# A change to a kernel

A Trainium2 kernel in raw Bass. Each change is traced through the code before it is run; then its result is given, and at the end why.

## The inputs

From the reference program:

~~~python
kernel_name = 'mk_xattn_ffn_d1_seqx_r2_e02f20'
~~~

The reference program's inputs, by name, type and shape:

~~~text
x: float32 [4, 1024, 1024]
ctx_512: float32 [4, 1024, 256]
L0_xattn_W0: float32 [8, 256, 128]
L0_xattn_a_self0: float32 [8, 128]
L0_xattn_a_neigh0: float32 [8, 128]
L0_xattn_b0: float32 [8, 128]
L0_xattn_W1: float32 [8, 1024, 128]
L0_xattn_a_self1: float32 [8, 128]
L0_xattn_a_neigh1: float32 [8, 128]
L0_xattn_b1: float32 [8, 128]
L0_ffn_Wr: float32 [1024, 1]
L0_ffn_br: float32 [1]
L0_ffn_W1: float32 [1024, 4096]
L0_ffn_b1: float32 [4096]
L0_ffn_W2: float32 [4096, 1024]
L0_ffn_b2: float32 [1024]
~~~

## The kernel

This version passes the check below. Parts that the changes do not touch are left out, as marked.

~~~python
from contextlib import ExitStack
import concourse.bass as bass
from concourse import mybir
F32 = mybir.dt.float32
F32R = mybir.dt.float32r
I32 = mybir.dt.int32
U32 = mybir.dt.uint32
ALU = mybir.AluOpType
ACT = mybir.ActivationFunctionType
AX = mybir.AxisListType
P = 128
B, N, D = 4, 1024, 1024
FI = 256
H, FO = 8, 128
FF = 4096
TOP = N // 8
NT = N // P
KI = FI // P
KD = D // P
HALF = 512
NV = 5
GROUP = 256
GT = GROUP // P
CAP = N // 2
CT = CAP // P
NQ = CAP // GROUP
# ... lines 27 to 29 left out
FG = 4
# ... lines 31 to 44 left out
        self.sem, self.base, self.n, self.loops = sem, 0, 0, []
    def inc(self, instruction):
        self.n += 1
        return instruction.then_inc(self.sem, 1)
    def value(self):
        return self.base + self.n
# ... lines 51 to 66 left out
    k.ident = sb("ident", [P, P])
    k.ones = sb("ones", [P, P])
# ... lines 69 to 96 left out
def make_ending(nc, sb, big, late, sem, k, a, out, rows_of, ps):
# ... lines 98 to 101 left out
    s.bn = sb("bn", [P, 2, 2, 6])
# ... lines 103 to 105 left out
    s.rstd = sb("rstd", [P, NT])
    s.tmp = sb("tmp", [P, NT])
    s.scale = sb("scale", [P, NT])
# ... lines 109 to 113 left out
    s.chosen = sb("chosen", [P, B * NV])
    s.token = sb("token", [P, B, 2], U32)
    s.weight = sb("weight", [P, B])
    with ExitStack() as place:
        s.w2s = [late(place, "fw2_hi", [P, FG, D], F32R), late(place, "fw2_lo", [P, FG, D], F32R)]
# ... lines 119 to 130 stand in the diff
    s.diag_made = sem("diag_made")
    s.spread = sem("spread")
    s.onehot_made = sem("onehot_made")
    s.picked = sem("picked")
    s.v = Count(sem("dve_step"))
    def done(ins):
        s.v.inc(ins)
        nc.vector.wait_ge(s.v.sem, s.v.value())
    s.done = done
    def sp_consts(e):
        e.dma_start(s.wr[:], a.wr.to_broadcast([P, D])).then_inc(s.consts_in, 16)
        e.dma_start(s.br[:], a.br.rearrange("(a o) -> a o", a=1).to_broadcast([P, 1])).then_inc(s.consts_in, 16)
    s.sp_consts = sp_consts
    def dve_consts(e):
        e.wait_ge(s.consts_in, 32)
        done(e.reduce_sum(s.wr_sum[:], s.wr[:], axis=AX.X))
        done(e.memset(s.ranks[:], 0.0))
    s.dve_consts = dve_consts
    def sp_x(e, b, first=False):
# ... lines 150 to 172 stand in the diff
    def dve_norm(e, b):
        mean = s.stats[:, :, 0]
        done(e.tensor_scalar(s.var[:], s.stats[:, :, 1], EPS, None, ALU.add))
        rsqrt(e, done, s.var[:], s.rstd[:], s.tmp[:])
        done(e.tensor_scalar(s.scale[:], s.rstd[:], 1.0, None, ALU.add))
# ... lines 178 to 185 left out
        s.v.inc(e.tensor_copy(s.values[:, :, 3], mean))
        s.v.inc(e.tensor_copy(s.values[:, :, 4], s.rstd[:]))
        e.wait_ge(s.v.sem, s.v.value())
        for t in range(NT):
            e.tensor_scalar(s.diag[:, t], k.ident[:], s.values[:, t, 1:2], None, ALU.mult).then_inc(s.diag_made, 1)
# ... lines 191 to 202 stand in the diff
        for t in range(NT):
            ins = e.matmul(spread_ps[:, t * P:(t + 1) * P], k.ones[:], s.diag[:, t], start=True, stop=True)
        ins.then_inc(s.spread, 1)
    s.pe_spread = pe_spread
    def dve_rank(e, b, t):
        if t == 0:
            e.wait_ge(s.spread, b + 1)
        own, at = s.values[:, t, 1:2], t * P
        if t:
            s.v.inc(e.tensor_scalar(counted[:, 0:at], spread_ps[:, 0:at], own, 0.0, ALU.is_ge, ALU.add,
                                    accum_out=s.ranks[:, t, 0:1]))
        s.v.inc(e.tensor_scalar(counted[:, at:], spread_ps[:, at:], own, 0.0, ALU.is_gt, ALU.add,
                                accum_out=s.ranks[:, t, 1:2]))
        done(e.scalar_tensor_tensor(out=s.same[:], in0=spread_ps[:, at:at + P], scalar=own, in1=k.below[:],
                                    op0=ALU.is_equal, op1=ALU.mult, accum_out=s.ranks[:, t, 2:3]))
# ... lines 218 to 224 left out
    def pe_pick(e, b):
        e.wait_ge(s.onehot_made, b * NT + NT)
        for t in range(NT):
            ins = e.matmul(pick_ps, s.diag[:, t], s.values[:, t], start=(t == 0), stop=(t == NT - 1))
        ins.then_inc(s.picked, 1)
# ... lines 230 to 235 left out
def make_ffn(nc, big, sem, k, s, a, out, rows_of, ps):
    f = Names()
    NTOK = B * TOP
    NO = 2 * B
    NGRP = NF // FG
# ... lines 241 to 259 stand in the diff
    w1_hi, w1_lo, w2_hi, w2_lo = sem("w1_hi"), sem("w1_lo"), sem("w2_hi"), sem("w2_lo")
    up_made, gelu, hid_hi, hid_lo = sem("up_made"), sem("gelu"), sem("hid_hi"), sem("hid_lo")
    down_made, added, row_made = sem("down_made"), sem("added"), sem("row_made")
    scattered, bias_in, tok_made = sem("scattered"), sem("bias_in"), sem("tok_made")
# ... lines 264 to 278 stand in the diff
                if not first:
                    e.wait_ge(w1_hi, c - FG + 1)
                    e.wait_ge(w1_lo, c - FG + 1)
                e.dma_start(w1[:, j], w1_src[:, :, bass.ds(c * P, P)]).then_inc(w1_in[j], 16)
                if not first:
                    e.wait_ge(w2_hi, c - FG + 1)
                    e.wait_ge(w2_lo, c - FG + 1)
# ... lines 286 to 341 stand in the diff
        e.wait_ge(wl_exp, 1)
        done(e.reciprocal(soft[:, 3:4], soft[:, 2:3]))
        e.tensor_scalar(wl[:], wl[:], soft[:, 3:4], None, ALU.mult).then_inc(wl_soft, 1)
# ... lines 345 to 347 left out
        e.wait_ge(fx_turned, NO)
        for b in range(B):
            v.inc(e.tensor_copy(acc[:, b], b2[:]))
        e.wait_ge(v.sem, v.value())
        def w2_low(c, j, i, first):
            e.wait_ge(w2_hi, c + 1)
            if not first:
                e.wait_ge(down_made, i * NO)
            e.tensor_tensor(w2s[1][:, j], w2[:, j], w2s[0][:, j].bitcast(F32), ALU.subtract).then_inc(w2_lo, 1)
        def turn(i, first=False, last=False):
            for j in range(FG):
                c = i * FG + j
                w2_low(c, j, i, first)
                if j < FG - 2:
                    w1_low(e, c + 2, j + 2, False)
                e.wait_ge(hid_hi, c + 1)
                if not first:
                    e.wait_ge(down_made, i * NO)
                e.tensor_tensor(hids[1][:, j], hid[:, j % 2], hids[0][:, j].bitcast(F32),
                                ALU.subtract).then_inc(hid_lo, 1)
            if not last:
                for j in range(2):
                    w1_low(e, (i + 1) * FG + j, j, False)
            for o in range(NO):
                b, h = o // 2, o % 2
                e.wait_ge(down_made, i * NO + o + 1)
                if not first:
                    e.wait_ge(added, (i - 1) * NO + o + 1)
                e.tensor_tensor(acc[:, b, h * HALF:(h + 1) * HALF], acc[:, b, h * HALF:(h + 1) * HALF],
                                ps[:, 2 + o % 2], ALU.add).then_inc(added, 1)
        turn(0, first=True)
        with e.Fori(1, NGRP - 1) as i:
            turn(i)
# ... lines 381 to 386 stand in the diff
    def act(e):
        def w1_high(i, j, first=False):
            e.wait_ge(w1_in[j], (i + 1) * 16)
            if not first:
                e.wait_ge(up_made, i * FG + j - 1)
# ... lines 392 to 402 stand in the diff
        e.wait_ge(s.base_out, B * NT * 16)
        def turn(i, first=False, last=False):
            for j in range(FG):
                c = i * FG + j
                e.wait_ge(w2_in[j], (i + 1) * 16)
                if not first:
                    e.wait_ge(down_made, i * NO)
                e.activation(w2s[0][:, j], w2[:, j], ACT.Copy).then_inc(w2_hi, 1)
                if j < FG - 2:
                    w1_high(i, j + 2)
                e.wait_ge(up_made, c + 1)
                if not (first and j < 2):
                    e.wait_ge(hid_lo, c - 1)
                e.activation(hid[:, j % 2], ps[:, j % 2], ACT.Gelu, bias=b1c(i, j)).then_inc(gelu, 1)
                e.wait_ge(gelu, c + 1)
                e.activation(hids[0][:, j], hid[:, j % 2], ACT.Copy).then_inc(hid_hi, 1)
            if not last:
                for j in range(2):
                    w1_high(i + 1, j)
        def b1c(i, j):
            return b1[:, i * FG + j:i * FG + j + 1] if isinstance(i, int) else b1[:, bass.ds(i * FG + j, 1)]
        turn(0, first=True)
        with e.Fori(1, NGRP - 1) as i:
            turn(i)
        turn(NGRP - 1, last=True)
    f.act = act
# ... lines 429 to 442 stand in the diff
        def turn(i, first):
            for j in range(FG):
                c = i * FG + j
                e.wait_ge(w1_lo, c + 1)
                if not (first and j < 2):
                    e.wait_ge(gelu, c - 1)
                for kk in range(KD):
                    for n, (w, x) in enumerate(PARTS):
                        ins = e.matmul(ps[:, j % 2], w1s[w][:, j % 2, kk], fxT[x][:, kk],
                                       start=(kk == 0 and n == 0), stop=(kk == KD - 1 and n == 2))
                ins.then_inc(up_made, 1)
            for o in range(NO):
                b, h = o // 2, o % 2
                if not (first and o < 2):
                    e.wait_ge(added, i * NO + o - 1)
                for j in range(FG):
                    if o == 0:
                        e.wait_ge(w2_lo, i * FG + j + 1)
                        e.wait_ge(hid_lo, i * FG + j + 1)
                    for n, (w, x) in enumerate(PARTS):
                        ins = e.matmul(ps[:, 2 + o % 2], hids[w][:, j, b * P:(b + 1) * P],
                                       w2s[x][:, j, h * HALF:(h + 1) * HALF],
                                       start=(j == 0 and n == 0), stop=(j == FG - 1 and n == 2))
                ins.then_inc(down_made, 1)
# ... lines 467 to 469 left out
def build_lead(nc, a, out, rows_dram, argmax_dram, place_dram, flag):
    LOAD_AT = {0: range(0, 4), 1: (4, 5), 2: (6, 7)}
    LEAD_AT = {S: (2 * S, 2 * S + 1) for S in range(NT // 2)}
    CHUNKS_G1 = {1: range(0, 3), 2: range(3, 6), 3: range(6, KD)}
    CHUNKS_NEXT_G0 = {6: range(KD)}
    ARGMAX_AT, LEADS_AT, ROWS_AT = 3, 4, 5
    TILE_AT = {4: range(0, 4), 5: range(4, NT)}
# ... lines 477 to 483 stand in the diff
        def maker(stack):
            return lambda name, shape, dt=F32: stack.enter_context(nc.sbuf_tensor(name, shape, dt))
        def late(stack, name, shape, dt):
            return stack.enter_context(nc.sbuf_tensor(name, shape, dt))
        ps = ctx.enter_context(nc.psum_tensor("ps", [P, 8, HALF], F32))
# ... lines 489 to 494 stand in the diff
        q = small("q", [P, 16])
        lead_sq = small("lead_sq", [P, NT])
        top = small("top", [P, NT, 8])
        top_at = small("top_at", [P, NT, 8], U32)
        argmax = small("argmax", [P, NT], U32)
# ... lines 500 to 517 left out
        def rows_of(b):
            return rows_dram[b], 0
        s = make_ending(nc, small, small, late, sem, k, a, out, rows_of, ps)
        v, done = s.v, s.done
# ... lines 522 to 528 stand in the diff
            cx = big("cx", [P, CT, FI])
            cs = big("cs", [P, 2 * FI])
            cxT = [big("cxT_hi", [P, KI, GROUP], F32R), big("cxT_lo", [P, KI, GROUP], F32R)]
            hT = [big("hT_hi", [P, 2, KD, GROUP], F32R), big("hT_lo", [P, 2, KD, GROUP], F32R)]
# ... lines 533 to 543 stand in the diff
        w0_hi, w0_lo, w1_hi, w1_lo = sem("lw0_hi"), sem("lw0_lo"), sem("lw1_hi"), sem("lw1_lo")
        b0_in, b1_in, b1_zero, b1_made = sem("b0_in"), sem("b1_in"), sem("b1_zero"), sem("b1_made")
        att_in = sem("att_in")
        cx_in, cx_turned, cx_hi, cx_lo = sem("cx_in"), sem("cx_turned"), sem("cx_hi"), sem("cx_lo")
        cs_in, cs_squared = sem("cs_in"), sem("cs_squared")
# ... lines 549 to 551 left out
        l0_made, l0_acts, h_sum, h_high, h_lo = (sem(x) for x in ("l0_made", "l0_acts", "h_sum", "h_high", "h_lo"))
        l1_made, l1_acts, y_made = sem("l1_made"), sem("l1_acts"), sem("y_made")
        y_out = [sem("y_out0"), sem("y_out1")]
        xa_in = [sem(f"xa_in{i}") for i in range(4)]
        xa_read, xa_squared, argmax_made, argmax_out = sem("xa_read"), sem("xa_squared"), sem("argmax_made"), sem("argmax_out")
        index_in, bound_made, bound_spread = sem("index_in"), sem("bound_made"), sem("bound_spread_made")
# ... lines 558 to 562 left out
        def pe_turn(e, b, gq, first=False):
# ... lines 564 to 567 left out
            for r in range(GT):
                for c in range(KI):
                    ins = e.transpose(ps[:, 4, (c * GT + r) * P:(c * GT + r + 1) * P],
                                      cx[:, gq * GT + r, c * P:(c + 1) * P], k.ident[:])
            ins.then_inc(cx_turned, 1)
        def act_turned(e, g, first=False):
            e.wait_ge(cx_turned, g + 1)
            if not first:
                e.wait_ge(l0_made, g * KD)
            e.activation(cxT[0][:], ps[:, 4].rearrange("p (c r) -> p c r", c=KI), ACT.Copy).then_inc(cx_hi, 1)
        def dve_turned(e, g):
            e.wait_ge(cx_hi, g + 1)
            e.tensor_tensor(cxT[1][:], ps[:, 4].rearrange("p (c r) -> p c r", c=KI),
                            cxT[0][:].bitcast(F32), ALU.subtract).then_inc(cx_lo, 1)
        def sp_square(e, n, first=False):
# ... lines 583 to 659 left out
        def sp_lead(e, n, first=False, par=0):
# ... lines 661 to 676 left out
        def dve_argmax(e, b, first=False):
# ... lines 678 to 710 left out
        def dve_pairs(e, b, first=False):
# ... lines 712 to 732 left out
        def dve_place(e, b, first=False):
# ... lines 734 to 757 left out
        def dve_list(e, b, first=False):
# ... lines 759 to 762 left out
        def pool_rows(e, b):
# ... lines 764 to 766 left out
            for r in range(CT):
                e.indirect_dma_start(out=cx[:, r], out_offset=None, in_=a.ctx, element_offset=b * N * FI,
                                     in_offset=bass.IndirectOffsetOnAxis(ap=ctx_list[:, r:r + 1], axis=0)
# ... lines 770 to 773 left out
            for t in range(NT):
                e.indirect_dma_start(out=next_index[:, t:t + 1], out_offset=None, in_=place_dram[b],
                                     in_offset=bass.IndirectOffsetOnAxis(ap=twice[:, t:t + 1], axis=0)
                                     ).then_inc(slot_in, 16)
        def dve_move_index(e, b):
            e.wait_ge(slot_in, (b + 1) * (NT * 16))
            e.wait_ge(v.sem, v.value())
            e.tensor_copy(s.index[:], next_index[:]).then_inc(index_moved, 1)
        def dve_bound_weights(e, i):
            part = w0s[0][:, i] if i < KI else w1s[0][:, :, (i - KI) * FO:(i - KI + 1) * FO]
            part = part.bitcast(F32)
            junk = s.products if i < KI else s.products.rearrange("p (c o) -> p c o", c=KD)
            col = Q_W0 + i if i < KI else Q_W1 + i - KI
            done(e.tensor_tensor_reduce(out=junk, in0=part, in1=part, scale=1.0, scalar=0.0, op0=ALU.mult,
                                        op1=ALU.add, accum_out=bounds[:, col:col + 1]))
# ... lines 789 to 797 stand in the diff
            e.wait_ge(cs_squared, B * NT // 2)
# ... lines 799 to 811 stand in the diff
                done(e.tensor_tensor(x, x, root_y, ALU.mult))
                done(e.tensor_scalar(x, x, 1.01, None, ALU.mult))
            w0, b0n, w1, e0, e1 = (att_sq[:, i:i + 1] for i in range(2, 7))
# ... lines 815 to 827 stand in the diff
            done(e.scalar_tensor_tensor(out=e1, in0=q[:, Q_LEAD:Q_LEAD + 1], scalar=-MASK, in1=e0,
                                        op0=ALU.mult, op1=ALU.add))
            done(e.tensor_scalar(e1, e1, 0.0, None, ALU.is_lt))
            done(e.tensor_scalar(e0, most[:], float(CAP), None, ALU.is_le))
            done(e.tensor_tensor(e1, e1, e0, ALU.mult))
# ... lines 833 to 842 stand in the diff
            for c in range(KI):
                e.dma_start(w0_raw[:, c].rearrange("p (h o) -> p h o", h=H), a.w0[:, c]).then_inc(w_in[0], 16)
            for n in range(4):
                sp_lead(e, n, first=True, par=n)
# ... lines 847 to 853 left out
            for c in range(KD):
                e.dma_start(w1_raw[:, c].rearrange("p (h o) -> p h o", h=H), a.w1[:, c]
                            ).then_inc(w_in[1 + c // (KD // 2)], 16)
# ... lines 857 to 860 left out
            def graph(b, first=False, last=False):
                for S in range(SLOTS):
# ... lines 863 to 870 left out
                    if S == 0 and first:
                        e.wait_ge(w1_lo, KD)
# ... lines 873 to 878 stand in the diff
                        sp_places(e, b + 1)
                    if not first:
                        for t in BASE_AT.get(S, ()):
                            s.sp_base(e, b - 1, t)
                    if S % 2 and S < SLOTS - 1:
                        sp_rows(e, b, S // 2)
# ... lines 885 to 901 stand in the diff
                for par in y_out:
                    e.wait_ge(par, (b + 1) * (CT // 2 * 16))
# ... lines 904 to 907 left out
            for b in range(B):
                pool_twice(e, b)
                pool_rows(e, b)
# ... lines 911 to 916 stand in the diff
            v.inc(e.memset(bounds[:], 0.0))
            v.inc(e.memset(lead_max[:], MASK))
            v.inc(e.memset(present[:], 0.0))
            v.inc(e.memset(most[:], 0.0))
# ... lines 921 to 926 left out
            for c in range(KI):
                e.wait_ge(w0_hi, c + 1)
                e.tensor_tensor(w0s[1][:, c], w0_raw[:, c], w0s[0][:, c].bitcast(F32), ALU.subtract).then_inc(w0_lo, 1)
# ... lines 930 to 1010 left out
            with e.Fori(1, B - 1) as b:
                v.enter(b, 1, LOOP_STEPS)
# ... lines 1013 to 1026 stand in the diff
            e.wait_ge(w_in[0], KI * 16)
            for c in range(KI):
                e.activation(w0s[0][:, c], w0_raw[:, c], ACT.Copy).then_inc(w0_hi, 1)
            e.wait_ge(b1_in, 32)
            e.activation(b1s[:], b1_raw, ACT.Copy).then_inc(b1_made, 1)
            for t in range(NT):
                act_squares(e, 0, t)
            for c in range(KD):
                e.wait_ge(w_in[1 + c // (KD // 2)], KD // 2 * 16)
                e.activation(w1s[0][:, c], w1_raw[:, c], ACT.Copy).then_inc(w1_hi, 1)
# ... lines 1037 to 1048 left out
            def graph(b, first=False, last=False):
                for S in range(SLOTS):
# ... lines 1051 to 1066 left out
                    if S in SQUARE_AT:
                        act_square(e, b * (NT // 2) + SQUARE_AT[S])
                    if S == NORM_AT and not first:
# ... lines 1070 to 1077 stand in the diff
            def choose(b):
                pe_count(e, b)
                pe_place(e, b)
# ... lines 1081 to 1084 left out
            e.wait_ge(w0_lo, KI)
# ... lines 1086 to 1088 left out
            e.wait_ge(w1_lo, KD)
            def graph(b, first=False, last=False):
                for S in range(SLOTS):
# ... lines 1092 to 1103 left out
                    if S == ROWS_AT and not last:
                        choose(b + 1)
                    if not first:
# ... lines 1107 to 1115 stand in the diff
    hidden_dram = nc.dram_tensor("hidden", (B * N, D), F32, kind="Internal").ap()
    full_rows = nc.dram_tensor("full_rows", (B * N, D), F32, kind="Internal").ap()
    with ExitStack() as ctx:
        def sem(name):
            return ctx.enter_context(nc.semaphore(name + "_full"))
        def maker(stack):
            return lambda name, shape, dt=F32: stack.enter_context(nc.sbuf_tensor(name + "_full", shape, dt))
        def late(stack, name, shape, dt):
            return stack.enter_context(nc.sbuf_tensor(name + "_full", shape, dt))
        ps = ctx.enter_context(nc.psum_tensor("ps_full", [P, 8, HALF], F32))
        small = maker(ctx)
        k = make_constants(small, sem)
        bn, stats = small("m_bn", [P, 2, 6]), small("m_stats", [P, 2])
        var, rstd, tmp = small("m_var", [P, 1]), small("m_rstd", [P, 1]), small("m_tmp", [P, 1])
        own, top, low = small("own", [P, 1]), small("row_max", [P, 1]), small("row_max_neg", [P, 1])
        total, inverse = small("row_sum", [P, 1]), small("row_inv", [P, 1])
# ... lines 1132 to 1134 left out
        def rows_of(b):
            return full_rows, b * N * D
        s = make_ending(nc, small, small, late, sem, k, a, out, rows_of, ps)
        v, done = s.v, s.done
        with ExitStack() as layers:
            big = maker(layers)
            w = big("w", [P, KD, D])
            a_self, a_neigh, bias = big("a_self", [P, D]), big("a_neigh", [P, D]), big("bias", [P, D])
# ... lines 1143 to 1155 left out
        t_in, t_scores, t_probs, t_turned, t_copied, t_mixed, t_low, t_exp, t_rows, t_out = (
            sem("t_" + x) for x in ("in", "scores", "probs", "turned", "copied", "mixed", "low", "exp", "rows", "out"))
# ... lines 1158 to 1185 left out
        def _(e):
            def program(e):
# ... lines 1188 to 1192 left out
                for L, (K, src, wsrc, asrc, nsrc, bsrc, dst) in enumerate(LAYERS):
# ... lines 1194 to 1197 left out
                    def tile(b, t, n):
                        e.wait_ge(f_free, n + 1)
                        e.dma_start(rows_in[:, 0:K * P], src[bass.ds((b * NT + t) * P, P), :]).then_inc(f_in, 16)
                    def row(b, h, t, n):
                        e.dma_start(mask[:], mask_dram[bass.ds((b * NT + t) * P, P), :]).then_inc(t_in, 16)
                        e.wait_ge(t_rows, n + 1)
                        e.dma_start(dst[bass.ds((b * NT + t) * P, P), bass.ds(h * FO, FO)], res[:]).then_inc(t_out, 16)
                    loops(e, L, tile, None, row)
                    e.wait_ge(t_out, (L + 1) * B * H * NT * 16)
                s.sp_consts(e)
                def graph(b, first=False):
                    s.sp_x(e, b, first)
                    for t in range(NT):
                        s.sp_base(e, b, t)
# ... lines 1212 to 1218 stand in the diff
            def program(e):
                k.pool(e)
                for b in range(B):
# ... lines 1222 to 1227 stand in the diff
        def _(e):
            def mask_tile(n):
                e.wait_ge(m_in, (n + 1) * 16)
# ... lines 1231 to 1240 left out
            def program(e):
# ... lines 1242 to 1328 left out
                graph(0, first=True)
                with e.Fori(1, B) as b:
# ... lines 1331 to 1336 stand in the diff
        def _(e):
            def program(e):
                def row(b, h, t, n):
                    e.wait_ge(t_scores, n + 1)
                    e.activation(prob[:], score[:], ACT.Exp, bias=low[:, 0:1], accum_out=total[:]).then_inc(t_probs, 1)
                    e.wait_ge(t_low, n + 1)
                    e.activation(below0[:], below0[:], ACT.Exp).then_inc(t_exp, 1)
                for L in range(2):
                    loops(e, L, None, None, row)
# ... lines 1346 to 1351 stand in the diff
        def _(e):
            def program(e):
                k.pe(e)
                weights = 0
                for L, (K, *_) in enumerate(LAYERS):
                    weights += K + 3
                    e.wait_ge(w_in, weights * 16)
                    def tile(b, t, n):
                        e.wait_ge(f_in, (n + 1) * 16)
                        for c in range(K):
                            ins = e.transpose(turned_ps[:, c * P:(c + 1) * P], rows_in[:, c * P:(c + 1) * P], k.ident[:])
                        ins.then_inc(f_turned, 1)
                        e.wait_ge(f_copied, n + 1)
                        for h in range(2):
                            for c in range(K):
                                ins = e.matmul(ps[:, 4 + h], rows_T[:, c], w[:, c, h * HALF:(h + 1) * HALF],
                                               start=(c == 0), stop=(c == K - 1))
                        ins.then_inc(f_made, 1)
                    def head(b, h, n):
                        e.wait_ge(h_diag, n + 1)
                        for t in range(NT):
                            ins = e.matmul(neigh_ps[:, t * P:(t + 1) * P], k.ones[:], diag[:, t], start=True, stop=True)
                        ins.then_inc(h_spread, 1)
                    def row(b, h, t, n):
                        e.wait_ge(t_probs, n + 1)
                        for c in range(NT):
                            ins = e.transpose(turned_ps[:, c * P:(c + 1) * P], prob[:, c * P:(c + 1) * P], k.ident[:])
                        ins.then_inc(t_turned, 1)
                        e.wait_ge(t_copied, n + 1)
                        for c in range(NT):
                            ins = e.matmul(ps[:, 6, 0:FO], prob_T[:, c], feat_head[:, c], start=(c == 0),
                                           stop=(c == NT - 1))
                        ins.then_inc(t_mixed, 1)
                    loops(e, L, tile, head, row)
# ... lines 1386 to 1391 stand in the diff
    def each_graph(name, shape, dt):
        return [nc.dram_tensor(f"{name}{b}", shape, dt, kind="Internal").ap() for b in range(B)]
    rows_dram = each_graph("layer_rows", (CAP, D), F32)
    argmax_dram, place_dram = each_graph("argmax", (N, 1), U32), each_graph("places", (N, 1), U32)
# ... lines 1396 to 1416 left out
    a.w0, a.w1 = by_chunk(dram("L0_xattn_W0")), by_chunk(dram("L0_xattn_W1"))
    a.as0, a.an0, a.b0 = dram("L0_xattn_a_self0"), dram("L0_xattn_a_neigh0"), dram("L0_xattn_b0")
    a.as1, a.an1, a.b1h = dram("L0_xattn_a_self1"), dram("L0_xattn_a_neigh1"), dram("L0_xattn_b1")
    a.b1 = as_row(a.b1h, "h o")
    a.wr, a.br = as_row(dram("L0_ffn_Wr"), "d o"), dram("L0_ffn_br")
    a.fw1, a.fb1 = dram("L0_ffn_W1"), dram("L0_ffn_b1")
# ... lines 1423 to 1427 left out
~~~

## The check

Each version is built for the chip and then run in the instruction-level simulator with its race detector on. The run must end, and the outputs must be finite and agree with the reference within bounds. A version can fail by a data race, a semaphore race, a deadlock, NaN or inf, wrong values, a read of memory that it has not written, or a refusal by the build. The simulator fills memory that was never written with NaN and refuses most reads of bytes that still belong to an earlier tile.

## Change 1, to the kernel above

~~~diff
--- before.py
+++ after.py
@@ -119,12 +119,15 @@
     s.x1 = big("x1", [P, NT, D])
     s.wr = big("wr", [P, D])
     s.diag = big("diag", [P, NT, P])
+    s.x1_last = s.x1
+    def x1_of(b):
+        return s.x1_last if isinstance(b, int) and b == B - 1 else s.x1
     spread_ps = ps[:, 5:7].rearrange("p a b -> p (a b)")
     s.products = spread_ps
     counted = s.diag[:].rearrange("p t c -> p (t c)")
     pick_ps = ps[:, 7, 0:NV]
     s.x_in = sem("x_in")
-    s.x1_made = [sem("x1_made0"), sem("x1_made1")]
+    s.x1_made = [sem(f"x1_made{t}") for t in range(NT)]
     s.base_made = sem("base_made")
     s.base_out = sem("base_out")
     s.consts_in = sem("consts_in")
@@ -150,23 +153,23 @@
         if not first:
             e.wait_ge(s.base_out, b * (NT * 16))
         for h in range(2):
-            e.dma_start(s.x1[:, h * NT // 2:(h + 1) * NT // 2],
+            e.dma_start(x1_of(b)[:, h * NT // 2:(h + 1) * NT // 2],
                         a.x[bass.ds(b * N + h * (N // 2), N // 2), :].rearrange("(t p) d -> p t d", p=P)
                         ).then_inc(s.x_in, 16)
     s.sp_x = sp_x
     def pool_x1(e, b):
         rows, first = rows_of(b)
         for t in range(NT):
-            e.indirect_dma_start(out=s.x1[:, t], out_offset=None, in_=rows, element_offset=first,
+            e.indirect_dma_start(out=x1_of(b)[:, t], out_offset=None, in_=rows, element_offset=first,
                                  in_offset=bass.IndirectOffsetOnAxis(ap=s.index[:, t:t + 1], axis=0),
-                                 compute_op=ALU.add).then_inc(s.x1_made[t // (NT // 2)], 16)
+                                 compute_op=ALU.add).then_inc(s.x1_made[t], 16)
     s.pool_x1 = pool_x1
     def dve_tile(e, b, t):
-        e.wait_ge(s.x1_made[t // (NT // 2)], (b + 1) * (NT // 2 * 16))
+        e.wait_ge(s.x1_made[t], (b + 1) * 16)
         for h in range(2):
-            s.v.inc(e.bn_stats(s.bn[:, t % 2, h], s.x1[:, t, h * HALF:(h + 1) * HALF]))
+            s.v.inc(e.bn_stats(s.bn[:, t % 2, h], x1_of(b)[:, t, h * HALF:(h + 1) * HALF]))
         e.wait_ge(s.v.sem, s.v.value())
-        s.v.inc(e.tensor_tensor_reduce(out=s.products, in0=s.x1[:, t], in1=s.wr[:], scale=1.0, scalar=0.0,
+        s.v.inc(e.tensor_tensor_reduce(out=s.products, in0=x1_of(b)[:, t], in1=s.wr[:], scale=1.0, scalar=0.0,
                                        op0=ALU.mult, op1=ALU.add, accum_out=s.dot[:, t:t + 1]))
         done(e.bn_aggr(s.stats[:, t], s.bn[:, t % 2].rearrange("p h s -> p (h s)")))
     s.dve_tile = dve_tile
@@ -191,12 +194,12 @@
     s.dve_norm = dve_norm
     def act_base(e, b, t):
         e.wait_ge(s.diag_made, b * NT + NT)
-        e.activation(s.x1[:, t], s.x1[:, t], ACT.Identity, scale=s.scale[:, t:t + 1],
+        e.activation(x1_of(b)[:, t], x1_of(b)[:, t], ACT.Identity, scale=s.scale[:, t:t + 1],
                      bias=s.shift[:, t:t + 1]).then_inc(s.base_made, 1)
     s.act_base = act_base
     def sp_base(e, b, t):
         e.wait_ge(s.base_made, b * NT + t + 1)
-        e.dma_start(out[bass.ds((b * NT + t) * P, P), :], s.x1[:, t]).then_inc(s.base_out, 16)
+        e.dma_start(out[bass.ds((b * NT + t) * P, P), :], x1_of(b)[:, t]).then_inc(s.base_out, 16)
     s.sp_base = sp_base
     def pe_spread(e, b):
         e.wait_ge(s.diag_made, b * NT + NT)
@@ -241,19 +244,20 @@
     fx = big("fx", [P, B, D])
     acc = fx
     rows = big("rows", [P, B, D])
+    token_fx = big("token_fx", [P, B, 3])
     fxT = [big("fxT_hi", [P, KD, NTOK], F32R), big("fxT_lo", [P, KD, NTOK], F32R)]
     w1 = big("fw1", [P, FG, KD, P])
     w1s = [big("fw1_hi", [P, 2, KD, P], F32R), big("fw1_lo", [P, 2, KD, P], F32R)]
     w2 = big("fw2", [P, FG, D])
-    hid = big("hid", [P, 2, NTOK])
-    hids = [big("hid_hi", [P, FG, NTOK], F32R), big("hid_lo", [P, FG, NTOK], F32R)]
     b2 = big("fb2", [P, D])
     w2s = s.w2s
     b1 = big("fb1", [P, NF])
     wl = big("wl", [P, P])
     soft = big("soft", [P, 4])
-    tok_in = sem("tok_in")
-    fx_made, fx_turned = sem("fx_made"), sem("fx_turned")
+    hid = big("hid", [P, 2, NTOK])
+    hids = [big("hid_hi", [P, FG, NTOK], F32R), big("hid_lo", [P, FG, NTOK], F32R)]
+    tok_in = [sem(f"tok_in{b}") for b in range(B)]
+    fx_made, rows_made, fx_turned = sem("fx_made"), sem("rows_made"), sem("fx_turned")
     fx_hi, fx_lo = sem("fx_hi"), sem("fx_lo")
     w1_in = [sem(f"w1_in{i}") for i in range(FG)]
     w2_in = [sem(f"w2_in{i}") for i in range(FG)]
@@ -264,15 +268,16 @@
     wl_turned, wl_soft, wl_exp, wl_back = sem("wl_turned"), sem("wl_soft"), sem("wl_exp"), sem("wl_back")
     w1_src = a.fw1.rearrange("(k p) f -> p k f", p=P)
     v, done = s.v, s.done
-    def groups(e, turn):
-        turn(0, True)
+    def groups(e, turn, first_done=False):
+        if not first_done:
+            turn(0, True)
         with e.Fori(1, NGRP) as i:
             turn(i, False)
     def sp_biases(e):
         with nc.allow_non_contiguous_dma(reason="the bias by partition, 16 KB"):
             e.dma_start(b1[:], a.fb1.rearrange("(c p) -> p c", p=P)).then_inc(bias_in, 16)
         e.dma_start(b2[:], a.fb2.rearrange("(a d) -> a d", a=1).to_broadcast([P, D])).then_inc(bias_in, 16)
-    def sp(e):
+    def sp(e, first):
         def turn(i, first):
             for j in range(FG):
                 c = i * FG + j
@@ -286,56 +291,84 @@
                 e.dma_start(w2[:, j], a.fw2[bass.ds(c * P, P), :]).then_inc(w2_in[j], 16)
                 if first and j == 0:
                     sp_biases(e)
-        groups(e, turn)
+        if first:
+            turn(0, True)
+        else:
+            groups(e, turn, first_done=True)
     f.sp = sp
+    def pool_tokens(e, b):
+        rows_source, first = rows_of(b)
+        e.wait_ge(tok_made, b + 1)
+        e.indirect_dma_start(out=rows[:, b], out_offset=None, in_=a.x, element_offset=b * N * D,
+                             in_offset=bass.IndirectOffsetOnAxis(ap=s.token[:, b, 0:1], axis=0)
+                             ).then_inc(tok_in[b], 16)
+        e.wait_ge(tok_in[b], 16)
+        e.indirect_dma_start(out=rows[:, b], out_offset=None, in_=rows_source, element_offset=first,
+                             in_offset=bass.IndirectOffsetOnAxis(ap=s.token[:, b, 1:2], axis=0),
+                             compute_op=ALU.add).then_inc(tok_in[b], 16)
+    f.pool_tokens = pool_tokens
     def pool(e):
-        for b in range(B):
-            e.wait_ge(tok_made, b + 1)
-            e.indirect_dma_start(out=fx[:, b], out_offset=None, in_=a.x, element_offset=b * N * D,
-                                 in_offset=bass.IndirectOffsetOnAxis(ap=s.token[:, b, 0:1], axis=0)
-                                 ).then_inc(tok_in, 16)
-            source, first = rows_of(b)
-            e.indirect_dma_start(out=rows[:, b], out_offset=None, in_=source, element_offset=first,
-                                 in_offset=bass.IndirectOffsetOnAxis(ap=s.token[:, b, 1:2], axis=0)
-                                 ).then_inc(tok_in, 16)
         e.wait_ge(s.base_out, B * NT * 16)
         for b in range(B):
             e.wait_ge(row_made, b + 1)
-            e.indirect_dma_start(out=out, element_offset=b * N * D, out_offset=bass.IndirectOffsetOnAxis(ap=s.token[:, b, 0:1], axis=0),
+            e.indirect_dma_start(out=out, element_offset=b * N * D,
+                                 out_offset=bass.IndirectOffsetOnAxis(ap=s.token[:, b, 0:1], axis=0),
                                  in_=rows[:, b], in_offset=None).then_inc(scattered, 16)
         e.wait_ge(scattered, B * 16)
     f.pool = pool
-    def dve_tokens(e):
-        done(e.memset(wl[:], 0.0))
-        for b in range(B):
-            v.inc(e.tensor_copy(s.token[:, b, 0:1], s.chosen[:, b * NV:b * NV + 1]))
-            v.inc(e.tensor_copy(s.token[:, b, 1:2], s.chosen[:, b * NV + 2:b * NV + 3]))
-            e.wait_ge(v.sem, v.value())
-            e.tensor_copy(wl[:, b:b + 1], s.chosen[:, b * NV + 1:b * NV + 2]).then_inc(tok_made, 1)
-    def dve_rows(e, b):
-        e.wait_ge(tok_in, 32 * B)
+    def dve_tokens(e, b):
         at = b * NV
-        done(e.tensor_tensor(rows[:, b], rows[:, b], fx[:, b], ALU.add))
-        done(e.tensor_scalar(fx[:, b], rows[:, b], s.chosen[:, at + 3:at + 4], s.chosen[:, at + 4:at + 5],
-                             ALU.subtract, ALU.mult))
-        e.scalar_tensor_tensor(out=rows[:, b], in0=rows[:, b], scalar=-1.0, in1=fx[:, b], op0=ALU.add,
-                               op1=ALU.add).then_inc(fx_made, 1)
+        mean, rstd = s.chosen[:, at + 3:at + 4], s.chosen[:, at + 4:at + 5]
+        if b == 0:
+            done(e.memset(wl[:], 0.0))
+        v.inc(e.tensor_copy(s.token[:, b, 0:1], s.chosen[:, at:at + 1]))
+        v.inc(e.tensor_copy(s.token[:, b, 1:2], s.chosen[:, at + 2:at + 3]))
+        v.inc(e.tensor_scalar(token_fx[:, b, 1:2], rstd, 1.0, None, ALU.add))
+        done(e.tensor_scalar(token_fx[:, b, 0:1], mean, rstd, -1.0, ALU.mult, ALU.mult))
+        done(e.tensor_scalar(token_fx[:, b, 2:3], token_fx[:, b, 0:1], -1.0, None, ALU.add))
+        e.tensor_copy(wl[:, b:b + 1], s.chosen[:, at + 1:at + 2]).then_inc(tok_made, 1)
+    f.dve_tokens = dve_tokens
+    def act_rows(e, b):
+        e.wait_ge(tok_in[b], 32)
+        e.wait_ge(tok_made, b + 1)
+        e.activation(fx[:, b], rows[:, b], ACT.Identity, scale=s.chosen[:, b * NV + 4:b * NV + 5],
+                     bias=token_fx[:, b, 0:1]).then_inc(fx_made, 1)
+        e.wait_ge(fx_made, b + 1)
+        e.activation(rows[:, b], rows[:, b], ACT.Identity, scale=token_fx[:, b, 1:2],
+                     bias=token_fx[:, b, 2:3]).then_inc(rows_made, 1)
+    f.act_rows = act_rows
+    def pe_turned(e, b):
+        e.wait_ge(fx_made, b + 1)
+        for q in (2 * b, 2 * b + 1):
+            c0 = q % 2 * 4
+            if q >= 4:
+                e.wait_ge(fx_lo, q - 3)
+            for c in range(4):
+                ins = e.transpose(ps[:, q % 4, c * P:(c + 1) * P], fx[:, b, (c0 + c) * P:(c0 + c + 1) * P], k.ident[:])
+            ins.then_inc(fx_turned, 1)
+    f.pe_turned = pe_turned
+    def act_turned(e, b):
+        for q in (2 * b, 2 * b + 1):
+            c = q % 2 * 4
+            e.wait_ge(fx_turned, q + 1)
+            e.activation(fxT[0][:, c:c + 4, b * P:(b + 1) * P], ps[:, q % 4].rearrange("p (c j) -> p c j", c=4),
+                         ACT.Copy).then_inc(fx_hi, 1)
+    f.act_turned = act_turned
+    def dve_turned(e, b):
+        for q in (2 * b, 2 * b + 1):
+            c = q % 2 * 4
+            e.wait_ge(fx_hi, q + 1)
+            e.tensor_tensor(fxT[1][:, c:c + 4, b * P:(b + 1) * P], ps[:, q % 4].rearrange("p (c j) -> p c j", c=4),
+                            fxT[0][:, c:c + 4, b * P:(b + 1) * P].bitcast(F32), ALU.subtract).then_inc(fx_lo, 1)
+    f.dve_turned = dve_turned
     def w1_low(e, c, j, first):
         e.wait_ge(w1_hi, c + 1)
         if not first:
             e.wait_ge(up_made, c - 1)
         e.tensor_tensor(w1s[1][:, j % 2], w1[:, j], w1s[0][:, j % 2].bitcast(F32), ALU.subtract).then_inc(w1_lo, 1)
     def dve(e):
-        dve_tokens(e)
         w1_low(e, 0, 0, True)
         w1_low(e, 1, 1, True)
-        for b in range(B):
-            dve_rows(e, b)
-        for q in range(NO):
-            b, c = q // 2, q % 2 * 4
-            e.wait_ge(fx_hi, q + 1)
-            e.tensor_tensor(fxT[1][:, c:c + 4, b * P:(b + 1) * P], ps[:, q % 4].rearrange("p (c j) -> p c j", c=4),
-                            fxT[0][:, c:c + 4, b * P:(b + 1) * P].bitcast(F32), ALU.subtract).then_inc(fx_lo, 1)
         e.wait_ge(wl_turned, 1)
         done(e.tensor_reduce(soft[:, 0:1], ps[:, 4, 0:P], AX.X, ALU.max))
         e.tensor_scalar(soft[:, 1:2], soft[:, 0:1], -1.0, None, ALU.mult).then_inc(wl_soft, 1)
@@ -381,6 +414,7 @@
         turn(NGRP - 1, last=True)
         for b in range(B):
             e.wait_ge(added, NGRP * NO)
+            e.wait_ge(rows_made, B)
             e.scalar_tensor_tensor(out=rows[:, b], in0=acc[:, b], scalar=s.weight[:, b:b + 1], in1=rows[:, b],
                                    op0=ALU.mult, op1=ALU.add).then_inc(row_made, 1)
     f.dve = dve
@@ -392,11 +426,6 @@
             e.activation(w1s[0][:, j % 2], w1[:, j], ACT.Copy).then_inc(w1_hi, 1)
         w1_high(0, 0, first=True)
         w1_high(0, 1, first=True)
-        for q in range(NO):
-            b, c = q // 2, q % 2 * 4
-            e.wait_ge(fx_turned, q + 1)
-            e.activation(fxT[0][:, c:c + 4, b * P:(b + 1) * P], ps[:, q % 4].rearrange("p (c j) -> p c j", c=4),
-                         ACT.Copy).then_inc(fx_hi, 1)
         e.wait_ge(wl_soft, 1)
         e.activation(wl[:], ps[:, 4, 0:P], ACT.Exp, bias=soft[:, 1:2], accum_out=soft[:, 2:3]).then_inc(wl_exp, 1)
         e.wait_ge(bias_in, 32)
@@ -429,14 +458,6 @@
     def pe(e):
         e.wait_ge(tok_made, B)
         e.matmul(ps[:, 4, 0:P], wl[:], k.ident[:], start=True, stop=True).then_inc(wl_turned, 1)
-        for q in range(NO):
-            b, c0 = q // 2, q % 2 * 4
-            e.wait_ge(fx_made, b + 1)
-            if q >= 4:
-                e.wait_ge(fx_lo, q - 3)
-            for c in range(4):
-                ins = e.transpose(ps[:, q % 4, c * P:(c + 1) * P], fx[:, b, (c0 + c) * P:(c0 + c + 1) * P], k.ident[:])
-            ins.then_inc(fx_turned, 1)
         e.wait_ge(wl_soft, 2)
         e.matmul(ps[:, 4, 0:B], wl[:], k.ident[:, 0:B], start=True, stop=True).then_inc(wl_back, 1)
         e.wait_ge(fx_lo, NO)
@@ -477,7 +498,7 @@
     SQUARE_AT = {SLOTS - NT // 2 + i: i for i in range(NT // 2)}
     NORM_AT, RANK_AT = 6, 7
     BASE_AT = {6: range(0, 4), 7: range(4, NT)}
-    Q_W0, Q_B0, Q_W1, Q_CTX, Q_A0, Q_A1, Q_LEAD = 0, 2, 3, 11, 12, 13, 14
+    Q_W0, Q_B0, Q_W1, Q_CTX, Q_A, Q_LEAD = 0, 2, 3, 11, 12, 13
     with ExitStack() as ctx:
         def sem(name):
             return ctx.enter_context(nc.semaphore(name))
@@ -489,6 +510,7 @@
         small = maker(ctx)
         k = make_constants(small, sem)
         b0 = small("b0", [P, H])
+        att = small("att", [4 * H, FO])
         att_sq = small("att_sq", [P, FO])
         bounds = small("bounds", [P, P])
         total = small("total", [P, 2])
@@ -522,7 +544,6 @@
         spread = s.diag
         with ExitStack() as layers:
             big = maker(layers)
-            w0s = [big("w0_hi", [P, KI, D], F32R), big("w0_lo", [P, KI, D], F32R)]
             w1s = [big("w1_hi", [P, KD, D], F32R), big("w1_lo", [P, KD, D], F32R)]
             b1s = big("b1s", [P, D], F32R)
             b1_rows = big("b1_rows", [P, P], F32R)
@@ -533,11 +554,13 @@
             relu0, exp0 = big("relu0", [P, 2, GROUP]), big("exp0", [P, 4, GROUP])
             relu1 = big("relu1", [P, 2, HALF])
             y = big("y", [P, 2, D])
+            with ExitStack() as shared:
+                s.x1_last = late(shared, "x1_last", [P, NT, D], F32)
+            w0s = [big("w0_hi", [P, KI, D], F32R), big("w0_lo", [P, KI, D], F32R)]
             xa = big("xa", [P, 4, D])
         ffn_ctx = ctx.enter_context(ExitStack())
         f = make_ffn(nc, maker(ffn_ctx), sem, k, s, a, out, rows_of, ps)
         w0_raw, w1_raw = y, s.x1
-        att = cs[0:2 * H, 0:2 * FO].rearrange("p (l o) -> p l o", l=2)
         b1_raw = s.diag[:].rearrange("p t c -> p (t c)")
         count_ps, place_ps, list_ps = ps[:, 7, 16:16 + NT], ps[:, 7, 32:33 + NT], ps[:, 7, 48:48 + CT]
         w_in = [sem("w0_in"), sem("w1_in_a"), sem("w1_in_b")]
@@ -789,9 +812,8 @@
         def dve_bound_rest(e):
             done(e.tensor_tensor_reduce(out=q[:, 0:H], in0=b0[:], in1=b0[:], scale=1.0, scalar=0.0, op0=ALU.mult,
                                         op1=ALU.add, accum_out=bounds[:, Q_B0:Q_B0 + 1]))
-            for i, col in enumerate((Q_A0, Q_A1)):
-                done(e.tensor_tensor_reduce(out=att_sq[0:2 * H], in0=att[:, i], in1=att[:, i], scale=1.0, scalar=0.0,
-                                            op0=ALU.mult, op1=ALU.add, accum_out=bounds[0:2 * H, col:col + 1]))
+            done(e.tensor_tensor_reduce(out=att_sq[0:4 * H], in0=att[:], in1=att[:], scale=1.0, scalar=0.0,
+                                        op0=ALU.mult, op1=ALU.add, accum_out=bounds[0:4 * H, Q_A:Q_A + 1]))
         def dve_verdict(e):
             e.wait_ge(att_in, 64)
             dve_bound_rest(e)
@@ -799,13 +821,13 @@
             done(e.tensor_reduce(bounds[:, Q_CTX:Q_CTX + 1], ctx_sq[:], AX.X, ALU.max))
             e.tensor_copy(bounds[:, Q_LEAD:Q_LEAD + 1], lead_max[:]).then_inc(bound_made, 1)
             e.wait_ge(bound_spread, 1)
-            v.inc(e.reduce_sum(total[:, 0:1], ps[:, 4, 0:P], axis=AX.X))
-            done(e.tensor_reduce(total[:, 1:2], ps[:, 4, 0:P], AX.X, ALU.max))
+            v.inc(e.reduce_sum(total[:, 0:1], ps[:, 5, 0:P], axis=AX.X))
+            done(e.tensor_reduce(total[:, 1:2], ps[:, 5, 0:P], AX.X, ALU.max))
             v.inc(e.tensor_scalar(spread[:, 0], k.ident[:], total[:, 0:1], None, ALU.mult))
             e.tensor_scalar(spread[:, 1], k.ident[:], total[:, 1:2], None, ALU.mult).then_inc(bound_made, 1)
             e.wait_ge(bound_spread, 2)
-            done(e.tensor_copy(q[:], ps[:, 4, P:P + 16]))
-            sums = ps[:, 4, 0:P]
+            done(e.tensor_copy(q[:], ps[:, 5, P:P + 16]))
+            sums = ps[:, 5, 0:P]
             root_t, root_y = att_sq[:, 0:1], att_sq[:, 1:2]
             def root(x):
                 rsqrt(e, done, x, root_y, root_t)
@@ -815,13 +837,13 @@
             done(e.tensor_reduce(w0, sums[:, Q_W0:Q_W0 + KI], AX.X, ALU.add))
             done(e.tensor_copy(b0n, sums[:, Q_B0:Q_B0 + 1]))
             done(e.tensor_reduce(w1, sums[:, Q_W1:Q_W1 + H], AX.X, ALU.max))
-            for x in (w0, b0n, w1, q[:, Q_CTX:Q_CTX + 1], q[:, Q_A0:Q_A0 + 1], q[:, Q_A1:Q_A1 + 1]):
+            for x in (w0, b0n, w1, q[:, Q_CTX:Q_CTX + 1], q[:, Q_A:Q_A + 1]):
                 root(x)
             done(e.tensor_tensor(e0, q[:, Q_CTX:Q_CTX + 1], w0, ALU.mult))
             done(e.tensor_tensor(e1, e0, b0n, ALU.add))
-            done(e.tensor_tensor(e0, e0, q[:, Q_A0:Q_A0 + 1], ALU.mult))
+            done(e.tensor_tensor(e0, e0, q[:, Q_A:Q_A + 1], ALU.mult))
             done(e.tensor_tensor(e1, e1, w1, ALU.mult))
-            done(e.tensor_tensor(e1, e1, q[:, Q_A1:Q_A1 + 1], ALU.mult))
+            done(e.tensor_tensor(e1, e1, q[:, Q_A:Q_A + 1], ALU.mult))
             done(e.tensor_tensor(e0, e0, e1, ALU.add))
             done(e.tensor_scalar(e0, e0, 4.0, UNDERFLOW, ALU.mult, ALU.add))
             done(e.tensor_scalar(q[:, Q_LEAD:Q_LEAD + 1], q[:, Q_LEAD:Q_LEAD + 1], 2.0 * ROUNDINGS, None, ALU.add))
@@ -833,10 +855,10 @@
             e.tensor_scalar(flag[:], e1, -1.0, 1.0, ALU.mult, ALU.add).then_inc(bound_made, 1)
         def pe_verdict(e):
             e.wait_ge(bound_made, 1)
-            e.matmul(ps[:, 4, 0:P], bounds[:], k.ident[:], start=True, stop=True).then_inc(bound_spread, 1)
+            e.matmul(ps[:, 5, 0:P], bounds[:], k.ident[:], start=True, stop=True).then_inc(bound_spread, 1)
             e.wait_ge(bound_made, 2)
-            e.matmul(ps[:, 4, 0:P], k.ones[:], spread[:, 0], start=True, stop=True)
-            e.matmul(ps[:, 4, P:2 * P], k.ones[:], spread[:, 1], start=True, stop=True).then_inc(bound_spread, 1)
+            e.matmul(ps[:, 5, 0:P], k.ones[:], spread[:, 0], start=True, stop=True)
+            e.matmul(ps[:, 5, P:2 * P], k.ones[:], spread[:, 1], start=True, stop=True).then_inc(bound_spread, 1)
         block = ctx.enter_context(nc.Block())
         @block.sync
         def _(e):
@@ -873,6 +895,11 @@
                         e.wait_ge(w1_hi, KD)
                     if S == 1 and first:
                         s.sp_x(e, 0, first=True)
+                    if S == NT // 2 and last:
+                        e.wait_ge(l0_made, B * NQ * KD)
+                        e.wait_ge(xa_read, B * NT)
+                        e.wait_ge(xa_squared, B * NT)
+                        s.sp_x(e, b, first=True)
                     if S == ARGMAX_AT and not last:
                         sp_argmax(e, b + 1)
                     if S == ROWS_AT and not last:
@@ -885,17 +912,19 @@
                 if b + 2 < B:
                     for t in LOAD_AT[0]:
                         sp_lead(e, (b + 2) * NT + t, par=t % 4)
-                if not first:
+                if not first and not last:
                     s.sp_x(e, b)
             for b in range(B):
                 graph(b, first=b == 0, last=b == B - 1)
             sp_rows(e, B - 1, CT - 1)
-            e.wait_ge(cs_squared, B * NT // 2)
             for i, src in enumerate((a.as0, a.an0, a.as1, a.an1)):
-                e.dma_start(att[i % 2 * H:(i % 2 + 1) * H, i // 2], src).then_inc(att_in, 16)
+                e.dma_start(att[i * H:(i + 1) * H], src).then_inc(att_in, 16)
+            for r, par in enumerate(y_out):
+                e.wait_ge(par, B * (CT // 2 * 16))
+            f.sp(e, first=True)
             for t in range(NT):
                 s.sp_base(e, B - 1, t)
-            f.sp(e)
+            f.sp(e, first=False)
         @block.gpsimd
         def _(e):
             def x1(b):
@@ -911,6 +940,8 @@
                 if b:
                     x1(b - 1)
             x1(B - 1)
+            for b in range(B):
+                f.pool_tokens(e, b)
             f.pool(e)
         @block.vector
         def _(e):
@@ -1013,14 +1044,24 @@
                 graph(b)
                 v.leave(B - 2)
             graph(B - 1, last=True)
-            dve_verdict(e)
+            for par in y_out:
+                e.wait_ge(par, B * (CT // 2 * 16))
+            for b in range(B - 1):
+                f.dve_tokens(e, b)
             for t in range(NT):
                 s.dve_tile(e, B - 1, t)
+                if t % 2:
+                    if t // 2 < B - 1:
+                        f.dve_turned(e, t // 2)
+            e.wait_ge(s.base_made, (B - 1) * NT)
             s.dve_norm(e, B - 1)
             for t in range(NT):
                 s.dve_rank(e, B - 1, t)
             s.dve_onehot(e, B - 1)
             s.dve_chosen(e, B - 1)
+            f.dve_tokens(e, B - 1)
+            dve_verdict(e)
+            f.dve_turned(e, B - 1)
             f.dve(e)
         @block.scalar
         def _(e):
@@ -1070,8 +1111,13 @@
                         for t in BASE_AT[S]:
                             s.act_base(e, b - 1, t)
             over_graphs(e, graph)
+            for b in range(B - 1):
+                f.act_rows(e, b)
+                f.act_turned(e, b)
             for t in range(NT):
                 s.act_base(e, B - 1, t)
+            f.act_rows(e, B - 1)
+            f.act_turned(e, B - 1)
             f.act(e)
         @block.tensor
         def _(e):
@@ -1107,9 +1153,12 @@
                         if S == RANK_AT:
                             s.pe_pick(e, b - 1)
             over_graphs(e, graph)
-            pe_verdict(e)
+            for b in range(B - 1):
+                f.pe_turned(e, b)
             s.pe_spread(e, B - 1)
             s.pe_pick(e, B - 1)
+            pe_verdict(e)
+            f.pe_turned(e, B - 1)
             f.pe(e)
 def build_full(nc, a, out, flag):
     mask_dram = nc.dram_tensor("mask", (B * N, N), F32, kind="Internal").ap()
@@ -1212,7 +1261,8 @@
                 graph(0, first=True)
                 with e.Fori(1, B) as b:
                     graph(b)
-                f.sp(e)
+                f.sp(e, first=True)
+                f.sp(e, first=False)
             whenever_flagged(e, program)
         @block.gpsimd
         def _(e):
@@ -1222,6 +1272,8 @@
                     e.wait_ge(index_made, b + 1)
                     e.wait_ge(s.x_in, (b + 1) * 32)
                     s.pool_x1(e, b)
+                for b in range(B):
+                    f.pool_tokens(e, b)
                 f.pool(e)
             whenever_flagged(e, program)
         @block.vector
@@ -1331,6 +1383,11 @@
                     v.enter(b, 1, END_STEPS)
                     graph(b)
                     v.leave(B - 1)
+                e.wait_ge(t_out, 2 * B * H * NT * 16)
+                for b in range(B):
+                    f.dve_tokens(e, b)
+                for b in range(B):
+                    f.dve_turned(e, b)
                 f.dve(e)
             whenever_flagged(e, program)
         @block.scalar
@@ -1346,6 +1403,9 @@
                 with e.Fori(0, B) as b:
                     for t in range(NT):
                         s.act_base(e, b, t)
+                for b in range(B):
+                    f.act_rows(e, b)
+                    f.act_turned(e, b)
                 f.act(e)
             whenever_flagged(e, program)
         @block.tensor
@@ -1386,6 +1446,8 @@
                 with e.Fori(0, B) as b:
                     s.pe_spread(e, b)
                     s.pe_pick(e, b)
+                for b in range(B):
+                    f.pe_turned(e, b)
                 f.pe(e)
             whenever_flagged(e, program)
 def build(nc, a, out):
~~~

### Trace

1. Hunk list.
- Ending setup: adds `s.x1_last` and `x1_of(b)`, and makes `s.x1_made` eight semaphores.
- `sp_x`, `pool_x1`, `dve_tile`, `act_base`, `sp_base`: use `x1_of(b)`.
- FFN buffers: adds `token_fx`, moves `hid` and `hids`, makes `tok_in` one semaphore per graph, adds `rows_made`.
- FFN code: `sp` is split into first and rest. `pool_tokens`, `dve_tokens`, `act_rows`, `pe_turned`, `act_turned` and `dve_turned` become per graph. The DVE end waits for `rows_made`.
- Lead constants: `Q_A` replaces `Q_A0` and `Q_A1`. `att` becomes a small buffer.
- Lead layout: `x1_last` is allocated and released, then `w0s` and `xa` take its bytes.
- Verdict: moves from bank 4 to bank 5.
- SP: loads graph 3's x at slot 4 of the last graph, drops the `cs_squared` wait, adds `y_out` waits, issues the FFN's first loads early.
- Pool, DVE, ACT, PE: new tails in both builds.

2. Overlay size. `x1_last` is 8*1024*4 = 32 KiB. `w0s` is 2*2*4 = 16 KiB and `xa` is 4*4 = 16 KiB, so it covers exactly those. The only visible growth outside the layer and FFN buffers is `att`, 512 B per partition. The full total cannot be formed from the printed lines.

3. Does the FFN overlay `x1_last` while it is live? Layer offsets: `w1s` 0-64, `b1s` to 68, `b1_rows` to 68.5, `cx` to 72.5, `cs` to 74.5, `cxT` to 78.5, `hT` to 110.5, `relu0` to 112.5, `exp0` to 116.5, `relu1` to 120.5, `y` to 128.5, `x1_last` to 160.5 KiB. FFN: `fx` 16, `rows` 32, `fxT` about 64, `w1` 80, `w1s` 96, `w2` 112, `b2` 116, small ones 116.7, `hid` 120.7, `hids` 136.7. Only `hids` reaches `x1_last`. ACT writes it after `e.wait_ge(s.base_out, B * NT * 16)`, and DVE writes its low half after `hid_hi`. The same wait protects `s.x1`, if `w2s` lies over it.

4. `cs` against the early `w1` load. `w1[:, 1]` and `w1[:, 2]` cover 68.05-76.05 KiB, which includes `cs`. SP no longer waits for `cs_squared`. ACT's last square is in slot 7, after the layer activations, so `y_out` alone does not cover it. However ACT then runs `act_base(2, 7)`, also in slot 7, and SP's `sp_base(e, 2, 7)` waits for `base_made` >= 24. ACT is a strict FIFO, so square 15 is finished by then. The order holds through `base_made`.

5. `xa` and `w0s` against the x load of graph 3. SP at slot 4 waits for `l0_made` >= 4*2*8 = 64, `xa_read` >= 32 and `xa_squared` >= 32. `CHUNKS_G1` finishes group 1 in slot 3 and the last graph starts no next group, so 64 arrives without a cycle. `dve_bound_weights` also reads `w0s[0]`; its call site is left out.

6. `x_in` itself. `sp_x(2)` is issued at the end of graph 2 and brings `x_in` from 64 to 96. `sp_x(3)` formerly waited for `base_out` >= 3*128 = 384, which implied that pool had consumed graph 2's x. Now the call is `s.sp_x(e, b, first=True)` at slot 4, and that wait is skipped. Its two DMAs add up to 32 more on the same semaphore. Pool's `x1(2)` runs after `pool_rows(3)`. Its `x_in` line is left out in the lead build; the full build prints `e.wait_ge(s.x_in, (b + 1) * 32)`, here 96.
Can 96 be met by a mixture, such as one half from `sp_x(2)` and one from `sp_x(3)`? The two target different buffers, so no buffer wait separates them. The Trainium skill (the DMA page) says that DMAs on one issuing queue do not complete in order and that two in flight on one semaphore can fill each other's count.

7. Is `sp_x(2)` known complete before slot 4 by another route? SP's printed waits there are `l0_made`, `xa_read` and `xa_squared`, besides the row stores in slots 1 and 3. PE's l0 work ends in slot 3. DVE first needs graph 2's x in `TILE_AT`, slots 4 and 5. ACT's base work is in slots 6 and 7, and SP's `sp_base(2, t)` comes after the new load. Nothing in slots 0-3 as printed depends on pool's `x_in` wait.
`y_out` may look like the same habit, but its later stores reuse a `y` slot that must have been stored before; `x_in` loses that protection with `x1_last`. SP lines 863-870 are left out and could hold a wait. On the printed lines the increments of `sp_x(3)` are unordered with both `sp_x(2)` and pool's wait for 96. If they mix, the accumulate gather could also start before graph 2's x has landed.

8. `x1_made[t]` takes one gather per graph. `dve_tile(3, t)` waits for 64, and gather 3 follows `index_moved`, so no mixture. In `pool_tokens`, `tok_in[b]` reaches 16, is waited, then 32. Both gathers are ordered, which the accumulate needs.

9. Deadlock in the tails. DVE at t = 1 runs `dve_turned(0)` and needs `fx_hi` >= 2. That needs ACT `act_rows(0)`, then `tok_in[0]` 32, then pool after `x1(3)`, whose inputs are ready. DVE's `tok_made` 1 came earlier. PE `pe_turned(2)` needs `fx_lo` 1 and 2, from `dve_turned(0)`. `pe_verdict` needs `bound_made`, and DVE's verdict needs `att_in` 64, issued by SP before its `y_out` wait. No cycle.

10. Values and PSUM. `act_rows` gives rows*rstd - mean*rstd and rows*(1+rstd) - mean*rstd - 1, as before. The in-place write waits for `fx_made`. `acc = fx` is overwritten after `fx_turned` NO, and the final DVE step waits for `rows_made` 4. Banks 0-3 serve the turns, 5-6 the spread, 7 the pick. The verdict uses bank 5 after `dve_chosen`, and `spread = s.diag` is free after the pick. One `Q_A` maximum over all 32 attention rows covers both old ones, so the bound only grows. `dve_norm(3)` overwrites `scale` after `base_made` >= 24.

11. Full build. `x1_last` stays `s.x1`, every `sp_x` after the first keeps `base_out`, and its DVE waits for `t_out` before writing `token_fx`. Nothing breaks there.

12. Weighing. The standing fault is `x_in`: pool's wait for graph 2 can be met by increments of graph 3's early load, because `first=True` removes the order. A detector that asks for order between increments and waits should report a semaphore race. Real timing would likely give right values. The unseen SP lines are the main doubt, the unseen `dve_bound_weights` site a smaller one. The forecast is a semaphore race.

Verdict before the run: it fails with a semaphore race (chance of passing: 36 in 100).

### Result

The version failed with a data race.

~~~text
RaceCondition: Single-core race (core 0)
WRITE(fw1) without proper synchronization with prior op WRITE(cs) which is Activation instruction #347, but this WRITE is only synchronized with Activation instructions through #346. The current op is SDMA packets on HWDGE queue of SP (qSPDynamicHW) engines 0,1,2,3,4,5,6,7,8,9,10,11,12,13,14,15 (#129 on engine 0).
Prior Instruction I-3801 : ACT Activation wait:S[cs_in]>=256 out=[dt.float32@cs_set:[[512, 128], [1, 512]], dt.float32@ctx_sq_set+15:[[16, 128], [1, 1]]] in=[dt.float32@cs_set:[[512, 128], [1, 512]], 0, 1, 0] func=ActivationFunctionType.Square  update:S[cs_squared]++1
Current Instruction I-310 :  SP DMACopy out=[dt.float32@fw1_set+2048:[[4096, 128], [128, 8], [1, 128]]] in=[dt.float32@in_L0_ffn_W1_dram_set+256:[[4096, 128], [524288, 8], [1, 128]]] queue=qSPDynamicHW mode=Copy oob_is_err=True cce_op=AluOpType.bypass single_packet=False ant_dge_precooked=True  update:S[w1_in2]+=16
~~~

## Trying a fix

SP's load of `w1[:, 2]` (`fw1` at 2048, `w1_in2`) overwrites `cs` while Activation #347, the square waiting for `cs_in` >= 256, that is square 15, is unordered; SP knows Activation only through #346. The change dropped SP's `cs_squared` wait. Step 4 relied on `base_made` >= 24, but line 1070's base loop is inside `if S == NORM_AT and not first:`, slot 6 only; tiles 4 to 7 are likely issued in left-out lines ahead of square 15. `y_out` does not cover it either. SP must wait for all 16 squares before the first FFN load; the attention loads now use their own buffer and need no such wait. The same kind of lost order may stand in step 6: `first=True` drops the `base_out` wait ahead of graph 3's `x_in` increments, so SP gets a wait for 96 there.

~~~diff
--- before.py
+++ after.py
@@ -900,4 +900,5 @@
                         e.wait_ge(xa_read, B * NT)
                         e.wait_ge(xa_squared, B * NT)
+                        e.wait_ge(s.x_in, b * 32)
                         s.sp_x(e, b, first=True)
                     if S == ARGMAX_AT and not last:
@@ -922,4 +923,5 @@
             for r, par in enumerate(y_out):
                 e.wait_ge(par, B * (CT // 2 * 16))
+            e.wait_ge(cs_squared, B * NT // 2)
             f.sp(e, first=True)
             for t in range(NT):
~~~

The count of 16 is reached only after square 15, so the load over `cs` follows it. Its inputs are issued by SP earlier, so no cycle arises. The wait for 96 counts loads issued by the end of graph 2 and puts graph 3's increments behind them. What remains is a second overlay fault hidden by the first, chiefly in left-out readers of `w0s`, `xa` and the layer buffers. A pass is more likely than not. Chance of passing: 72 in 100.

The patched version passed the check.

The pass confirms that the wait for 16 removes the reported race and that neither wait deadlocks; the patched version was not run on a chip. The `cs_squared` hunk cures the fault. The `x_in` hunk holds graph 3's load until graph 2's x has landed. No run shows it was needed: that the order was lost is a guess, since SP lines 863-870 are left out.

## Why change 1 failed

The deciding rule comes from the message and the code: a DMA write over reused bytes must be ordered after each compute engine's last access to the old buffer. Before the change the wait for the squares stood ahead of the attention loads, because `att` lay in `cs`, and it also held back the FFN loads behind them. On a chip nothing else printed orders the load after the last square, so that square could read weight bytes or damage the FFN weights.

The trace in hindsight. Step 4 found the right pair of buffers, then closed it falsely with "ACT then runs `act_base(2, 7)`, also in slot 7". No printed `act_base` of graph 2 follows the last square, and the message agrees. The lines that issue tiles 4 to 7 are left out, so their place ahead of the square is inferred from the message. Strict FIFO helps only if the signalling op comes later.

Steps 6, 7 and 12 made `x_in` the leading fault on an incomplete chain with SP lines left out. The run reported a data race instead and named no semaphore race. The patched version waits for 96 before that load, so its pass does not tell whether the order was missing without the wait.

To carry over. When a change drops a wait or issues a write earlier into bytes laid over an older buffer, find the last accesses to those bytes. Then check, by the indentation and slot of each branch, that for a compute access the semaphore relied on is raised by the access itself, by a compute op issued after it on the same in-order engine, or by an op that follows a wait or an explicit drain covering it.
